# A change to a kernel

A Trainium2 kernel in raw Bass. Each change is traced through the code before it is run; then its result is given, and at the end why.

## The inputs

From the reference program:

~~~python
kernel_name = 'mk_xattn_ffn_d2_seqx_r4_8f49d8'
~~~

The reference program's inputs, by name, type and shape:

~~~text
x: float32 [8, 256, 256]
ctx_768: float32 [8, 256, 192]
mask_BxS_bf1: bool [8, 256]
mask_BxS2_bf1: bool [8, 256]
L0_xattn_Wq: float32 [256, 128]
L0_xattn_Wk: float32 [192, 128]
L0_xattn_Wv: float32 [192, 256]
L0_xattn_W_film_in: float32 [256, 512]
L0_xattn_b_film_in: float32 [512]
L0_xattn_W_film_out: float32 [256, 512]
L0_xattn_b_film_out: float32 [512]
L0_xattn_g_norm_in: float32 [256]
L0_xattn_b_norm_in: float32 [256]
L0_xattn_g_norm_out: float32 [256]
L0_xattn_b_norm_out: float32 [256]
L0_xattn_g_ffn: float32 [256]
L0_xattn_b_ffn: float32 [256]
L0_xattn_W1: float32 [256, 1024]
L0_xattn_b1: float32 [1024]
L0_xattn_W2: float32 [1024, 256]
L0_xattn_b2: float32 [256]
L0_xattn_log_dt: float32 [256]
L0_xattn_A_re: float32 [256, 64]
L0_xattn_A_im: float32 [256, 64]
L0_xattn_C_re: float32 [256, 64]
L0_xattn_C_im: float32 [256, 64]
L0_xattn_D_skip: float32 [256]
L0_xattn_mod_gate: float32 []
L0_ffn_q_nw: float32 [255, 256]
L0_ffn_q_nb: float32 [255]
L0_ffn_q_w1: float32 [256, 256, 16]
L0_ffn_q_b1: float32 [256, 16]
L0_ffn_q_w2: float32 [256, 16, 256]
L0_ffn_q_b2: float32 [256, 256]
L0_ffn_k_nw: float32 [255, 256]
L0_ffn_k_nb: float32 [255]
L0_ffn_k_w1: float32 [256, 256, 16]
L0_ffn_k_b1: float32 [256, 16]
L0_ffn_k_w2: float32 [256, 16, 256]
L0_ffn_k_b2: float32 [256, 256]
L0_ffn_v_nw: float32 [255, 256]
L0_ffn_v_nb: float32 [255]
L0_ffn_v_w1: float32 [256, 256, 16]
L0_ffn_v_b1: float32 [256, 16]
L0_ffn_v_w2: float32 [256, 16, 256]
L0_ffn_v_b2: float32 [256, 256]
L0_ffn_f_nw: float32 [255, 256]
L0_ffn_f_nb: float32 [255]
L0_ffn_f_w1: float32 [256, 256, 16]
L0_ffn_f_b1: float32 [256, 16]
L0_ffn_f_w2: float32 [256, 16, 256]
L0_ffn_f_b2: float32 [256, 256]
L1_xattn_wq: float32 [256, 256]
L1_xattn_bq: float32 [256]
L1_xattn_wk: float32 [192, 256]
L1_xattn_bk: float32 [256]
L1_xattn_wv: float32 [192, 256]
L1_xattn_bv: float32 [256]
L1_xattn_wo: float32 [256, 256]
L1_xattn_bo: float32 [256]
L1_ffn_router_w: float32 [256, 8]
L1_ffn_router_bias: float32 []
L1_ffn_gate_w: float32 [8, 256, 128]
L1_ffn_up_w: float32 [8, 256, 128]
L1_ffn_down_w: float32 [8, 128, 256]
L1_ffn_s_gate_w: float32 [256, 512]
L1_ffn_s_up_w: float32 [256, 512]
L1_ffn_s_down_w: float32 [512, 256]
~~~

## The kernel

This version passes the check below. Parts that the changes do not touch are left out, as marked.

~~~python
from contextlib import ExitStack
import numpy as np
import concourse.bass as bass
from concourse import mybir
ALU = mybir.AluOpType
ACT = mybir.ActivationFunctionType
AX_X = mybir.AxisListType.X
F32 = mybir.dt.float32
BF16 = mybir.dt.bfloat16
I32 = mybir.dt.int32
U8 = mybir.dt.uint8
P = 128
B = 8
S = 256
D = 256
DCTX = 192
CP = DCTX // 2
ST = S // P
DC = D // P
NT = B * ST
# ... lines 21 to 28 left out
NN, NL, LW, DEPTH = 255, 256, 16, 8
# ... lines 30 to 56 left out
def wait_apart(eng, handle, value):
    eng.to_reg(value)
    eng.wait_ge(handle, 1)
    eng.wait_ge(handle, value)
# ... lines 61 to 74 left out
    def mark(self, ins):
        self.n += 1
        ins.then_inc(self.s, 1)
        return self.n
    def wait(self, n=None):
# ... lines 80 to 83 left out
    def wait_apart(self):
        wait_apart(self.eng, self.s, self.base + self.n)
    def end(self):
        assert self.n == self.per, f"the turn has {self.n} steps"
class Core:
    def __init__(self, nc, ctx, dram):
        self.nc, self.ctx, self.dram, self.own = nc, ctx, dram, []
# ... lines 91 to 96 left out
        self.loads = [self.sem("x_loaded"), self.sem("ctx_loaded")]
        self.setup = self.sem("constants_set")
# ... lines 99 to 102 left out
    def sb(self, ctx, name, shape, dt=F32, side="left"):
        return ctx.enter_context(self.nc.sbuf_tensor(name, shape, dt, side=side))
    def shared(self, ctx, name, *parts):
        sizes = [[int(np.prod(shape)) for shape in part] for part in parts]
        whole = self.sb(ctx, name, [P, max(sum(n) for n in sizes)])
        views = []
        for part, n in zip(parts, sizes):
            at = 0
            for shape, k in zip(part, n):
                v = whole[:, at:at + k]
                if len(shape) == 2:
                    v = v.rearrange("p (a b) -> p a b", a=shape[0])
                if len(shape) == 3:
                    v = v.rearrange("p (a b c) -> p a b c", a=shape[0], b=shape[1])
                views.append(v)
                at += k
        return views
    def ps(self, ctx, name, shape, dt=F32):
        return ctx.enter_context(self.nc.psum_tensor(name, shape, dt))
    def sem(self, name):
        handle = self.nc.alloc_semaphore(name=name)
        self.own.append(handle)
        return handle
    def lasting_sem(self, name):
        return self.nc.alloc_semaphore(name=name)
    def phase(self, stage, *args, **kwargs):
        self.own = []
        stage(self, *args, **kwargs)
        self.nc.clear_and_free_semaphores(self.own)
        self.nc.all_engine_barrier()
    def flag(self, name, per=1):
        return Signal(self.sem(name), per)
# ... lines 135 to 145 left out
        def sb(name, shape, dt=F32):
            return core.sb(ctx, "a_" + name, shape, dt)
# ... lines 148 to 194 left out
def first_stage(core, ctx, kr, ki, weights, leaves, tokens):
    nc, dram = core.nc, core.dram
    R = H0 * ST
    HALF = R // 2
    HD = D // 2
    with ExitStack() as own:
        def sb(name, shape, dt=F32):
            return core.sb(own, name, shape, dt)
        def shared(name, *parts):
            return core.shared(own, name, *parts)
# ... lines 205 to 212 left out
        dcr, dci, etop = shared("s4_dC_a_etop", [[HD], [HD]], [[R, TOPK]])
# ... lines 214 to 217 left out
        *tmp, film_t = shared("s4_steps_a_film", [[HD]] * 8, [[DC, D]])
        zr, pair = shared("s4_Z_re_a_pair", [[NCP, HD]], [[HALF, S]])
        zi, xn2, v2 = shared("s4_Z_im_a_third", [[NCP, HD]], [[ST, D], [ST, D]])
        part0, rest = shared("s4_product0_a_rest", [[NA // 2, HD]], [[R, S]])
        part1, prob = shared("s4_product1_a_prob", [[NA // 2, HD]], [[R, S]])
        part = [part0, part1]
        (wr, wi, gr, gi, act1, prod, f_out, spec, yspec, attnT, ctT, x1, xt0, xt1, h, hT, xr,
         out) = shared("s4_tables_a_work",
# ... lines 226 to 236 left out
        st, mv = sb("a_stats", [P, 2, ST, 6]), sb("a_mean_var", [P, 2, ST, 2])
# ... lines 238 to 240 left out
        xnT, qk, score = sb("a_xnT", [P, DC, S]), sb("a_qk", [P, 2, S]), sb("a_score", [P, R, S])
        top = sb("a_top", [P, R, TOPK])
        nmax, einv = sb("a_nmax", [P, R]), sb("a_einv", [P, R])
        pA, pB, pC, pH = (core.ps(own, "a_ps" + n, [P, 2, S]) for n in "ABCH")
        pW = core.ps(own, "a_psW", [P, 4, 2, S])
        pk = pW[0:NA].rearrange("a k h s -> a (k h s)").rearrange("a (d h c) -> a d h c", d=HD, h=2)
        log_in, fields, kdft_in, x_first = (core.sem("s4_" + n) for n in (
            "log_dt_in", "fields_in", "kernel_dft_in", "x_first_in"))
        chain, tables_built, picked = (core.sem("s4_" + n) for n in ("steps", "leaf_tables", "picks"))
        asked, given, g_blank, khalf = (core.sem("s4_" + n) for n in (
            "act_asked", "act_given", "G_blank", "K_half"))
        tables, kdone, kevac, fdone, spectrum_in = (core.sem("s4_" + n) for n in (
            "tables", "k", "k_evac", "f", "spectrum_in"))
        film_set = core.sem("a_film_set")
        sig = core.flag
        masks, bias_cast, bias_rest = (core.sem("a_" + n) for n in ("masks", "bias_cast",
# ... lines 257 to 271 left out
        hT_ps, hT_sb = sig("a_hT_ps"), sig("a_hT_sb")
        up_ps, up_sb = sig("a_up_ps", HC), sig("a_up", HC)
        dn_ps, dn_sb = sig("a_down_ps"), sig("a_down")
        o_var, o_rs, o_sb, done = sig("a_o_var"), sig("a_o_rstd"), sig("a_o"), sig("a_done")
# ... lines 276 to 282 stand in the diff
            return (ksb[NA * q:NA * (q + 1)].rearrange("a (h d) c -> a h d c", h=2)[:, :, d],
                    pk[:, d, :, 2 * q:2 * q + 2].rearrange("a d h c -> a h d c"))
        with nc.Block() as block:
            @block.sync
            def _(sp):
# ... lines 288 to 304 left out
            def _(pool):
                do = Chain(pool, core.sem("a_pool_steps"))
                wide = [P, ST, D]
                def factors(f):
                    q, n = slice(f * ST, (f + 1) * ST), ST
# ... lines 310 to 317 left out
                def next_factors(n):
                    reached_apart(pool, n_var, n)
                    q = slice(n * ST, (n + 1) * ST)
                    do(standard_factors(core, pool, do, tokens.factor[:, q], n_hold[:],
                                        tokens.mv[:, q, 1]))
# ... lines 323 to 334 left out
                def root(n, var, rs, i):
                    reached_apart(pool, var, i)
                    do(rstd_of(pool, do, rstd[:, n, :], mv[:, n, :, 1], half[:, 0:ST]))
                    do(pool.tensor_tensor(off[:, n, :], mv[:, n, :, 0], rstd[:, n, :], ALU.mult))
                    pool.tensor_scalar(off[:, n, :], off[:, n, :], -1.0, None, ALU.mult
                                       ).then_inc(rs.s, 1)
# ... lines 341 to 366 left out
                def step(i):
# ... lines 368 to 371 left out
                    if has(z):
# ... lines 373 to 376 left out
                        root(1, o_var, o_rs, z)
                        reached(pool, o_sb, z)
                        do(pool.tensor_tensor(out[:], out[:], g_out[:].unsqueeze(1)
                                              .to_broadcast(wide), ALU.mult))
# ... lines 381 to 387 stand in the diff
                        pool.tensor_tensor(f_out[:, :, D:2 * D], f_out[:, :, D:2 * D],
                                           xn[m % SLOTS][:], ALU.add).then_inc(xt_pre.s, 1)
                        reached(pool, spec_sb, m)
                        pool.wait_ge(spectrum_in, 2)
# ... lines 392 to 428 left out
                for i in STEPS[1:]:
                    step(i)
            @block.scalar
            def _(act):
                def bias_parts():
# ... lines 434 to 436 left out
                    for r in (slice(32, 64), slice(64, 65)):
# ... lines 438 to 467 left out
                def projected(f):
                    reached(act, xT_ps, f)
                    act.activation(xnT[:], pA[:], ACT.Copy).then_inc(xT_sb.s, 1)
# ... lines 471 to 581 left out
            def _(dve):
                do = Chain(dve, chain)
                def stats(buffer, mean_var, tiles, src, signal):
# ... lines 585 to 622 left out
                def pairs_of(b):
                    reached(dve, taken, b)
                    for n in range(2):
                        q = slice(n * HALF, (n + 1) * HALF)
# ... lines 627 to 632 left out
                def step(i):
                    m, b, e, z = i, i + 1, i - 1, i - 2
                    if has(e):
# ... lines 636 to 644 left out
                        stats(st[:, 0], mv[:, 0], range(ST), lambda t: x_e[:, t, :], h_var)
                    if has(z):
# ... lines 647 to 651 left out
                        stats(st[:, 1], mv[:, 1], range(ST), lambda t: xr[:, t, :], o_var)
# ... lines 653 to 655 left out
                    if has(m):
# ... lines 657 to 663 left out
                                pW[:, t, 0, :], ALU.mult, ALU.mult))
                        do.wait()
                        dve.tensor_tensor(x1[:], x1[:], pW[:, 0:2, 1, :], ALU.add
# ... lines 667 to 673 stand in the diff
                            eight(b, r)
                            take(r, range(R))
                        eight(b, 3)
# ... lines 677 to 685 left out
                def next_stats(n):
                    reached(dve, done, n)
                    released(dve, n_var, n)
                    for t in range(ST):
                        do.mark(dve.bn_stats(n_st[:, t, :], core.x[:, n * ST + t, :]))
                    do.wait_apart()
                    for t in range(ST):
                        last = dve.bn_aggr(tokens.mv[:, n * ST + t, :], n_st[:, t, :])
                    last.then_inc(n_var.s, 1)
                def x_stats(f):
                    stats(x_st, x_mv, range(f * ST, (f + 1) * ST), lambda t: core.x[:, t, :], x_var)
# ... lines 697 to 814 left out
            def _(pe):
# ... lines 816 to 825 left out
                def values(f, g):
                    at = f * S + g * P
# ... lines 828 to 876 left out
                def step(i):
# ... lines 878 to 950 left out
                    if has(f):
# ... lines 952 to 956 left out
                        for c in range(DC):
                            pe.matmul(pB[:, 0, :], wq[:, c, :], xnT[:, c, :], start=(c == 0),
# ... lines 959 to 968 left out
                    if has(f):
# ... lines 970 to 973 left out
                        for t in range(ST):
                            for n in range(H0):
                                r = slice(DH0 * n, DH0 * (n + 1))
                                q = slice(DH0 * n, DH0 * n + 1)
# ... lines 978 to 984 left out
                    if has(m):
# ... lines 986 to 990 left out
                        for t in range(ST):
                            for part in range(2):
                                for k in range(2):
                                    last = pe.matmul(pA[:, t, :],
                                                     idft[:, k, part, t * P:(t + 1) * P],
                                                     yspec[:, part, k * D:(k + 1) * D],
                                                     start=(part == 0 and k == 0),
                                                     stop=(part == 1 and k == 1))
# ... lines 999 to 1004 left out
                for i in STEPS:
                    step(i)
def standard_factors(core, pool, do, out, hold, var):
    do(rstd_of(pool, do, out, var, core.minus_half[:]))
    do(pool.tensor_tensor(hold, var, out, ALU.mult))
    do.mark(pool.tensor_tensor(hold, hold, out, ALU.mult))
    do.wait_apart()
    do(pool.tensor_scalar(hold, hold, D / (D - 1), None, ALU.mult))
    do.mark(pool.tensor_tensor(hold, hold, core.plus_half[:], ALU.pow))
# ... lines 1014 to 1019 stand in the diff
        self.factor = core.sb(ctx, "token_factor", [P, NT])
class Norms:
    def __init__(self, core, ctx, name, kinds, tiles=ST):
        self.core, self.kinds, self.tiles = core, kinds, tiles
        self.st = core.sb(ctx, name + "_stats", [P, tiles, 6])
        self.mv = core.sb(ctx, name + "_mean_var", [P, kinds, tiles, 2])
        self.rstd = core.sb(ctx, name + "_rstd", [P, kinds, tiles])
        self.half = core.sb(ctx, name + "_minus_half", [P, tiles])
        self.var = core.flag(name + "_var", kinds)
        self.rs = core.flag(name + "_rs", kinds)
    def stats(self, dve, do, n, src):
        for t in range(self.tiles):
            do.mark(dve.bn_stats(self.st[:, t, :], src(t)))
        do.wait_apart()
        for t in range(self.tiles):
            last = dve.bn_aggr(self.mv[:, n, t, :], self.st[:, t, :])
        last.then_inc(self.var.s, 1)
    def root(self, pool, do, i, n):
        reached_apart(pool, self.var, i, n + 1)
        rstd_of(pool, do, self.rstd[:, n, :], self.mv[:, n, :, 1], self.half[:]
                ).then_inc(self.rs.s, 1)
    def normal(self, dve, i, n, dst, src):
        reached(dve, self.var, i, n + 1)
        reached(dve, self.rs, i, n + 1)
        for t in range(self.tiles):
            last = dve.tensor_scalar(dst[:, t, :], src(t), self.mv[:, n, t, 0:1],
                                     self.rstd[:, n, t:t + 1], ALU.subtract, ALU.mult)
        return last
GROUP = 8
NG8 = NL // GROUP
PAIRS8 = NG8 // 2
UNITS = NT + NG8 - 1
# ... lines 1052 to 1063 left out
class Leaves:
    def __init__(self, core, ctx):
        self.path = core.sb(ctx, "leaf_path", [P, 2, NL], BF16)
        self.table = core.sb(ctx, "leaf_table", [P, 2, NG8 + 1], BF16)
        self.tri = core.sb(ctx, "earlier_rows", [P, P], BF16)
        self.unit_leaf = core.sb(ctx, "unit_leaf", [P, NG8])
        self.group_no = core.sb(ctx, "group_no", [P, NG8])
# ... lines 1071 to 1074 left out
        self.ints = core.sb(ctx, "leaf_ints", [P, 2 + 4 + NT + 2 * NG8], I32)
        self.power = core.sb(ctx, "word_powers", [P, WORDS], I32)
        self.bit = core.sb(ctx, "word_bits", [P, WORDS])
    def build(self, pool, do):
        do(pool.memset(self.path[:], 0.0))
        for level in range(DEPTH):
            nodes = 1 << level
            for c in range(1 if level < DEPTH - 1 else 2):
                for half, sign in enumerate((-1.0, 1.0)):
                    here = self.path[:, c, :].rearrange("p (a h i) -> p a h i", a=nodes, h=2)
                    here = here[:, :, half, :]
                    do(pool.affine_select(
                        out=here, in_=here, compare_op=ALU.not_equal, fill=sign,
# ... lines 1088 to 1090 left out
        for h in range(2):
            here = self.table[:, h, 0:NG8]
# ... lines 1093 to 1098 left out
        do(pool.affine_select(out=self.tri[:], in_=self.tri[:], compare_op=ALU.is_gt, fill=0.0,
                              base=0, pattern=[[1, P]], channel_multiplier=-1))
# ... lines 1101 to 1103 left out
        here = self.bit[:]
        do(pool.memset(here, 1.0))
        do(pool.affine_select(out=here, in_=here, compare_op=ALU.is_ge, fill=0.0, base=0,
                              pattern=[[-WORD, WORDS]], channel_multiplier=1))
        do(pool.affine_select(out=here, in_=here, compare_op=ALU.is_ge, fill=0.0, base=WORD - 1,
                              pattern=[[WORD, WORDS]], channel_multiplier=-1))
        n = 0
        for width, step, base, by_row in ((2, P, 0, 1), (4, NL, 0, 0), (NT, P, 0, 1),
                                          (NG8, 1, 0, 0), (NG8, P, 0, 1)):
# ... lines 1113 to 1116 left out
    def convert(self, dve, do):
        n = 2 + 4 + NT
        units = self.ints[:, n + NG8:n + 2 * NG8]
        do.mark(dve.tensor_copy(self.table[:, :, NG8], self.ints[:, 0:2]))
# ... lines 1121 to 1124 left out
        do.mark(dve.tensor_copy(self.group_no[:], self.ints[:, n:n + NG8]))
# ... lines 1126 to 1131 left out
class GroupWeights:
    def __init__(self, core, ctx):
        self.w1 = core.sb(ctx, "leaf_w1", [P, DC, NG8 * P])
        self.w2 = core.sb(ctx, "leaf_w2", [P, NG8 * D])
        self.b1 = core.sb(ctx, "leaf_b1", [P, 4, NG8])
# ... lines 1137 to 1141 left out
    def load_pair(self, sp, f, pair):
        at = (f * PAIRS8 + pair) * P
        rows = self.rows[at:at + P]
# ... lines 1145 to 1149 left out
    def load_biases(self, sp):
        for f in range(4):
            at = f * PAIRS8 * P
            rows = self.rows[at:at + PAIRS8 * P, DC * GH:DC * GH + 2]
            sp.dma_start(self.b1[:, f, :].rearrange("p (g c) -> p g c", c=2),
                         rows.rearrange("(g p) c -> p g c", p=P)).then_inc(self.b1_in, 16)
class Places:
    def __init__(self, core, ctx, nf):
        self.groups = core.sb(ctx, f"groups{nf}", [P, nf, NT, NG8], BF16)
        self.earlier = core.sb(ctx, f"earlier_groups{nf}", [P, nf, NT + 1, NG8], BF16)
class Routing:
    NF = 3
    ITEMS = B + 2 * B
    def __init__(self, core, ctx, tokens, leaves, places, rows, leaf_i, nw, xnT, banks):
        self.core, self.tokens, self.leaves = core, tokens, leaves
        self.places, self.rows, self.leaf_i, self.nw, self.xnT = places, rows, leaf_i, nw, xnT
# ... lines 1166 to 1172 stand in the diff
        self.psT = psX[0][:].rearrange("p (c s) -> p c s", c=DC)
        self.psG = psX[1][:, 0:ST * (NG8 + 1)].rearrange("p (t g) -> p t g", t=ST)
        self.psL, self.psS = ([b[:].rearrange("p (c s) -> p c s", c=2) for b in part]
                              for part in (psL, psS))
        self.loaded = [core.sem(f"r_loaded{f}") for f in range(self.NF)]
        (self.ready, self.var, self.rs, self.norm, self.T_ps, self.T_sb, self.L_ps, self.side_sb,
         self.S_ps, self.leaf_sb, self.G_ps, self.G_sb, self.routed, self.leaves_known) = (
            core.sem("r_" + n) for n in ("ready", "var", "factor_out", "norm", "T_ps", "T_sb", "L_ps",
# ... lines 1181 to 1185 left out
    def sync(self, sp):
        dram = self.core.dram
        for n, f in enumerate("qkv"):
            sp.dma_start(self.nw[:, n, :, :], dram[f"L0_ffn_{f}_nwT"]
                         .rearrange("(c p) n -> p c n", p=P)).then_inc(self.loaded[n], 16)
            nbs = dram[f"L0_ffn_{f}_nb"].rearrange("(n a) -> n a", a=1)
            sp.dma_start(self.nb[:, n, 0:1], nbs[0:P]).then_inc(self.loaded[n], 16)
# ... lines 1193 to 1202 stand in the diff
    def act_find(self, act, n):
        act.wait_ge(self.S_ps, n + 1)
        if n >= 2:
# ... lines 1206 to 1208 left out
    def act(self, act):
        for i in range(self.ITEMS + 1):
            if i < B:
                self.act_turned(act, i)
# ... lines 1213 to 1234 stand in the diff
                                     ALU.subtract, ALU.mult)
        last.then_inc(self.norm, 1)
    def dve_sides(self, dve, n):
        f = self.item(n)[1]
        nb = self.nb
        if n == 0 or n == B or n == B + 1:
            dve.wait_ge(self.loaded[f], 16 * 3)
            for c, k in enumerate((P, self.MASKED)):
# ... lines 1243 to 1248 left out
        for c, k in enumerate((P, self.MASKED)):
# ... lines 1250 to 1252 left out
    def dve_take(self, dve, do, n):
# ... lines 1254 to 1256 left out
        at = slice(b * ST, (b + 1) * ST)
        do.mark(dve.tensor_copy(groups[:, f, at, :], self.psG[:, :, 0:NG8]))
        dve.tensor_copy(self.rows[:, at, leaf_at(f)], self.psG[:, :, NG8]).then_inc(self.G_sb, 1)
# ... lines 1260 to 1284 left out
    def pe_logits(self, pe, n):
# ... lines 1286 to 1291 left out
        for c, k in enumerate((P, self.MASKED)):
            for d in range(DC):
                last = pe.matmul(self.psL[n % 2][0:k, c, :], self.nw[:, f, d, c * P:c * P + k],
                                 self.xnT[:, b, d, :], start=(d == 0), stop=(d == DC - 1))
        last.then_inc(self.L_ps, 1)
    def pe_follow(self, pe, n):
# ... lines 1298 to 1300 left out
        for h in range(2):
            for c, k in enumerate((P, self.MASKED)):
# ... lines 1303 to 1315 left out
class LeafBiases:
# ... lines 1317 to 1319 left out
        self.core, self.leaf_i = core, leaf_i
# ... lines 1321 to 1323 left out
    def gather(self, pool, b):
        n = b % self.SLOTS
        for f in range(3):
            for t in range(ST):
                pool.indirect_dma_start(
                    self.slots[n][:, f, t, :], None, self.core.dram["group_b2"],
                    bass.IndirectOffsetOnAxis(self.leaf_i[:, b * ST + t, f:f + 1], 0)
# ... lines 1331 to 1336 left out
class LastBiases:
    def __init__(self, core, leaf_i, weights):
        self.core, self.leaf_i, self.weights = core, leaf_i, weights
        self.added = core.lasting_sem("last_biases_added")
    def pool_ahead(self, pool):
        for t in range(NT):
            pool.indirect_dma_start(
                self.core.x[:, t, :], None, self.core.dram["group_b2"],
                bass.IndirectOffsetOnAxis(self.leaf_i[:, t, 3:4], 0),
                compute_op=ALU.add).then_inc(self.added, 16)
    def sync_ahead(self, sp):
        self.weights.load(sp)
# ... lines 1349 to 1355 stand in the diff
            return core.sb(own, f"{name}_{n}", shape, dt)
        run = [sb(f"start{n}", [P, NG8 // 2 + NG8]) for n in range(2)]
# ... lines 1358 to 1368 stand in the diff
        psX, psH = ([core.ps(own, f"{name}_ps{w}{n}", [P, 512]) for n in range(2)] for w in "XH")
        psY = [core.ps(own, f"{name}_psY{n}", [P, 512]) for n in range(3)]
        psZ = core.ps(own, f"{name}_psZ", [P, 512])
        counted, count_in, ranked, steps_at, words_ps, words_in = (
            core.sem(f"{name}_{n}") for n in ("counted", "count_in", "ranked", "steps_at", "words_ps",
                                              "words_in"))
# ... lines 1375 to 1381 stand in the diff
        route = None
        if tokens:
            route = Routing(core, own, tokens, leaves, places, rows, leaf_i, nw, xnT,
                            (psX, psH, psY[1:3]))
        pair_base = weights.loads
        weights.loads += nf
# ... lines 1388 to 1391 left out
        def last_unit(t):
            return min(t + NG8 - 1, UNITS - 1)
# ... lines 1394 to 1398 left out
        def read_later(eng, found, f, u):
            if f == 0 and u == LATER:
                for k in range(1, nf):
                    found.append(read_words(eng, k))
        def next_group(eng, found, f, u, group):
            if u == 0:
                return 0
            at = u - 1
            bit = eng.alloc_register(f"{name}_bit{f}_{u}")
            here = eng.alloc_register(f"{name}_group{f}_{u}")
            eng.reg_alu(bit, found[f][at // WORD], at % WORD, ALU.logical_shift_right)
            eng.reg_alu(bit, bit, 1, ALU.bitwise_and)
            eng.reg_add(here, group, bit)
            return eng.snap(here, min_val=max(0, u - NT + 1), max_val=min(u, NG8 - 1))
        with nc.Block() as block:
            @block.gpsimd
            def _(pool):
                def place(f):
                    pool.wait_ge(slots_in, f + 1)
                    if route:
                        pool.wait_ge(route.norm, B)
                        pool.wait_ge(route.G_sb, route.ITEMS if f else B)
                    for t in range(NT):
                        pool.indirect_dma_start(
                            core.sorted_x[first + f],
                            bass.IndirectOffsetOnAxis(slot_i[:, f, t:t + 1], 0),
                            rows[:, t, 0:width(first + f)], None).then_inc(placed[f], 16)
                def give_back(f):
                    for t in range(NT):
                        pool.wait_ge(token_in, f * NT + t + 1)
                        pool.wait_ge(y_sb, no(f, last_unit(t)) + 1)
# ... lines 1430 to 1449 stand in the diff
                    n = f * NT + t
                    if t == 0:
                        sp.wait_ge(placed[f], 16 * NT)
                    if n >= RING:
                        sp.wait_ge(x_ps, n - RING + 1)
                        sp.wait_ge(token_in, n - RING + 1)
                    sp.dma_start(xs[n % RING][:, 0:width(first + f)],
                                 core.sorted_x[first + f][t * P:(t + 1) * P, :]
                                 ).then_inc(tile_in[n % RING], 16)
# ... lines 1459 to 1466 left out
                for t in range(RING):
                    tile(0, t)
                for f in range(nf):
                    for t in range(RING, NT):
                        tile(f, t)
                    if f + 1 < nf:
                        for j in range(EARLY):
                            pair(f + 1, j)
                        for t in range(RING):
                            tile(f + 1, t)
                        for j in range(EARLY, PAIRS8):
# ... lines 1478 to 1480 left out
            def _(act):
# ... lines 1482 to 1490 left out
                def fetch(f, u, g):
                    if u < NG8 and u % 2 == 0:
# ... lines 1493 to 1497 left out
                    act.activation(w1[n % 3][:], weights.w1[:, :, bass.ds(g * P, P)], ACT.Copy
                                   ).then_inc(w_sb, 1)
                def activate(f, u, g):
# ... lines 1501 to 1504 left out
                    act.activation(act_h[n % 2][:], psH[n % 2][:, 0:P],
                                   ACT.Gelu if gelu else ACT.Relu,
                                   bias=weights.b1[:, first + f, bass.ds(g, 1)]
# ... lines 1508 to 1519 left out
                for n, (f, u) in enumerate(order):
# ... lines 1521 to 1527 left out
                    elif u + 3 >= UNITS and f + 1 < nf:
                        turned(f + 1, u + 3 - UNITS)
            @block.vector
            def _(dve):
                do = Chain(dve, chain)
                LOW = NG8 // 2
                here = at[:].rearrange("p t g -> p (t g)")
                def starts(f, k):
                    if k == 0:
                        dve.wait_ge(counted, f + 1)
                        dve.tensor_copy(run[0][:, LOW + 1:], psZ[:, 0:NG8 - 1]
                                        ).then_inc(count_in, 1)
                        dve.wait_ge(count_in, f + 1)
                    for n in ((0, 1), (2, 3, 4))[k]:
                        old, new = run[n % 2], run[1 - n % 2]
                        by = 1 << n
                        do(dve.tensor_tensor(new[:, LOW:], old[:, LOW:],
                                             old[:, LOW - by:LOW - by + NG8], ALU.add))
# ... lines 1546 to 1561 left out
                def slots(f, k):
                    if k == 0:
                        dve.wait_ge(ranked, f + 1)
                        ranks = psZ if f else psY[0]
                        do(dve.tensor_tensor(at[:], ranks[:].rearrange("p (t g) -> p t g", g=NG8),
                                             run[1][:, LOW:].unsqueeze(1)
                                             .to_broadcast([P, NT, NG8]), ALU.add))
                        do(dve.tensor_tensor(here, here, places.groups[:, f]
                                             .rearrange("p t g -> p (t g)"), ALU.mult))
                    else:
                        do(dve.tensor_reduce(slot[:, f, :], at[:], AX_X, ALU.add))
                        dve.tensor_copy(slot_i[:, f, :], slot[:, f, :]).then_inc(slots_in, 1)
# ... lines 1574 to 1577 left out
                def rank_later(f, u):
                    if f or nf == 1:
# ... lines 1580 to 1591 left out
                        if u == at_u + 6:
                            slots(k, 1)
                        if u == at_u + 12:
                            pack(k)
# ... lines 1596 to 1603 stand in the diff
                    n = no(f, u)
                    dve.wait_ge(h_act, n + 1)
                    if n >= 2:
                        dve.wait_ge(y_ps, n - 1)
                    dve.scalar_tensor_tensor(hT[n % 2][:], xT[:, DC, bass.ds(g * -P + u * P, P)],
# ... lines 1609 to 1624 stand in the diff
                if route:
                    route.dve_first(dve, do)
                    for i in range(route.ITEMS + 2):
                        if i + 2 < B:
# ... lines 1629 to 1663 left out
                order = [(f, u) for f in range(nf) for u in range(UNITS)]
                for n, (f, u) in enumerate(order):
# ... lines 1666 to 1673 left out
                    elif u + 3 >= UNITS and f + 1 < nf:
# ... lines 1675 to 1679 left out
            def _(pe):
                def turn(f, t):
                    n = f * NT + t
                    pe.wait_ge(tile_in[n % RING], 16 * (n // RING + 1))
                    if n >= 2:
                        pe.wait_ge(x_sb, n - 1)
                    for c in range(DC):
                        pe.transpose(psX[n % 2][:, c * P:(c + 1) * P],
                                     xs[n % RING][:, c * P:(c + 1) * P], core.ident[:])
                    pe.transpose(psX[n % 2][:, DC * P:(DC + 1) * P],
                                 xs[n % RING][:, leaf_at(first + f):leaf_at(first + f) + 1]
# ... lines 1691 to 1798 left out
def token_attention(core, leaves, weights, places, rows, leaf_i, biases):
    nc, dram = core.nc, core.dram
    MASKED, SLOTS4 = 127, 4
    with ExitStack() as own:
        def sb(n, shape, dt=F32):
            return core.sb(own, "t_" + n, shape, dt)
# ... lines 1805 to 1819 left out
        loaded, ready = core.sem("t_loaded"), core.sem("t_ready")
        qkv_in = [core.sem(f"t_qkv_in{n}") for n in range(SLOTS4)]
        whole = core.sem("t_qkv_whole")
        qk_ps, qk_sb = ([core.sem(f"t_{w}{n}") for n in "qk"] for w in ("ps_", "sb_"))
        (s_ps, max_sb, p_sb, pT_ps, pT_sb, o_ps, y_sb, kept, yT_ps, yT_sb, l_ps, side_sb,
         f_ps, leaf_sb, g_ps, g_sb) = (
            core.sem("t_" + n) for n in ("s_ps", "max_sb", "p_sb", "pT_ps", "pT_sb",
                                         "o_ps", "y_sb", "y_kept", "yT_ps", "yT_sb", "l_ps",
                                         "side_sb", "f_ps", "leaf_sb", "g_ps", "g_sb"))
        mchain, ychain, cchain = (core.sem("t_dve_" + n) for n in ("max", "y", "count"))
        QKV = 3 * 16
        with nc.Block() as block:
            @block.sync
            def _(sp):
# ... lines 1834 to 1853 left out
            def _(pool):
# ... lines 1855 to 1859 left out
            def _(act):
# ... lines 1861 to 1895 left out
            def _(dve):
# ... lines 1897 to 1905 left out
                def result(b):
# ... lines 1907 to 1909 left out
                    for t in range(ST):
                        here = rows[:, b * ST + t, 0:D]
# ... lines 1912 to 1940 left out
                def take(b):
                    do = Chain(dve, cchain, b, 3)
                    dve.wait_ge(g_ps, b + 1)
                    at = slice(b * ST, (b + 1) * ST)
                    do.mark(dve.tensor_copy(places.groups[:, 0, at, :], psG[:, :, 0:NG8]))
                    dve.tensor_copy(rows[:, at, leaf_at(3)], psG[:, :, NG8]).then_inc(g_sb, 1)
# ... lines 1947 to 1979 left out
            def _(pe):
# ... lines 1981 to 2079 left out
        def sb(n, shape):
            return core.sb(ctx, "c_" + n, shape, side="right")
# ... lines 2082 to 2102 left out
def second_attention(core, weights, last, ahead):
    nc, dram = core.nc, core.dram
    PAIRS = H1 // 2
    with ExitStack() as own:
        def sb(n, shape, dt=F32):
            return core.sb(own, "c_" + n, shape, dt)
        wq, wk, wv, wo, bq, bk, bv, bo = weights.buffers
        loaded, N_LOADS = weights.loaded, weights.LOADS
        xn, xnT = sb("xn", [P, ST, D]), sb("xnT", [P, DC, S])
# ... lines 2112 to 2123 left out
        ready, blank = core.sem("c_ready"), core.sem("c_blank")
        fetched = [core.sem(f"c_fetched{b}") for b in range(B)]
# ... lines 2126 to 2134 left out
        nchain, dchain, pchain = (core.sem("c_" + n) for n in ("dve_norm", "dve", "pool"))
        READY = 1 + 4
        with nc.Block() as block:
            @block.sync
            def _(sp):
# ... lines 2140 to 2147 left out
            def _(pool):
# ... lines 2149 to 2155 left out
                def front_root(b):
                    do = Chain(pool, pchain, b, 1)
                    reached(pool, norms.var, b)
                    rstd_of(pool, do, norms.rstd[:, 0, :], norms.mv[:, 0, :, 1], norms.half[:]
                            ).then_inc(norms.rs.s, 1)
# ... lines 2161 to 2186 left out
            def _(act):
                def turned_x(b):
                    reached(act, xT_ps, b)
                    act.activation(xnT[:], psY[0][:], ACT.Copy).then_inc(xT_sb.s, 1)
# ... lines 2191 to 2232 left out
            def _(dve):
                def rows_of(b):
                    return lambda t: core.x[:, b * ST + t, :]
                def statistics(b):
# ... lines 2237 to 2245 left out
                    last.then_inc(norms.var.s, 1)
# ... lines 2247 to 2288 left out
                for t in v:
                    dve.memset(t[:], 0.0).then_inc(blank, 1)
                dve.memset(top[:], 0.0).then_inc(blank, 1)
                dve.wait_ge(blank, 3)
                for t in v:
                    dve.memset(t[:, :, :, SUM_ROW:SUM_ROW + 1], 1.0).then_inc(blank, 1)
                statistics(0)
                normalise(0)
                dve.wait_ge(blank, 5)
# ... lines 2298 to 2334 left out
            def _(pe):
# ... lines 2336 to 2344 left out
                def value_product(b):
# ... lines 2346 to 2348 left out
                    for g in range(ST):
                        for k in range(2):
                            at = b * S + g * P
# ... lines 2352 to 2354 left out
                def head_product(out, w, src, n, signal):
                    for c in range(2):
                        at = (2 * n + c) * P
# ... lines 2358 to 2513 left out
MT = 4
MS = MT * P
# ... lines 2516 to 2521 left out
        def sb(n, shape, dt=F32):
            return core.sb(ctx, "m_" + n, shape, dt)
# ... lines 2524 to 2547 left out
def moe(core, weights):
    nc, dram = core.nc, core.dram
    TURNS = B * S // MS
    with ExitStack() as own:
        def sb(n, shape, dt=F32):
            return core.sb(own, "m_" + n, shape, dt)
        gate, up, down, router, bias, lower = weights.buffers
        loaded, N_LOADS = weights.loaded, weights.LOADS
        xn, xnT = sb("xn", [P, MT, D]), sb("xnT", [P, DC, MS])
# ... lines 2557 to 2568 left out
        ready = core.sem("m_ready")
        sig = core.flag
        norm, t_ps, t_sb, r_ps, cen, exps, weights, shared, out_sb = (
# ... lines 2572 to 2575 left out
        stored = core.sem("m_stored")
        nchain, dchain, pchain = core.sem("m_dve_norm"), core.sem("m_dve"), core.sem("m_pool")
        DVE_STEPS, POOL_STEPS = 21, 1
        out = dram["out"].rearrange("b (t p) d -> p (b t) d", p=P)
        with nc.Block() as block:
            @block.sync
            def _(sp):
                with sp.Fori(0, TURNS) as i:
                    reached(sp, out_sb, i)
                    sp.dma_start(out[:, bass.ds(i * MT, MT), :], acc[:]).then_inc(stored, 16)
                sp.wait_ge(stored, 16 * TURNS)
            @block.gpsimd
            def _(pool):
# ... lines 2589 to 2595 left out
            def _(act):
# ... lines 2597 to 2618 left out
            def _(dve):
# ... lines 2620 to 2669 left out
                def step(i, b):
                    do = Chain(dve, dchain, i, DVE_STEPS)
                    product(i, 0)
                    for u in range(NU):
# ... lines 2674 to 2679 left out
                        if u == NH - 1:
                            reached(dve, d_ps, i, NH)
                            dve.wait_ge(stored, 16 * i)
                            dve.tensor_tensor(acc[:], psX[:], core.x[:, bass.ds(i * MT, MT), :],
                                              ALU.add).then_inc(shared.s, 1)
# ... lines 2685 to 2706 left out
            def _(pe):
# ... lines 2708 to 2762 left out
def program(nc, dram):
    with ExitStack() as ctx:
        core = Core(nc, ctx, dram)
        leaf_i = core.sb(ctx, "leaf_rows", [P, NT, 4], I32)
        with ExitStack() as tables:
            leaves = Leaves(core, tables)
            tokens = TokenFactors(core, tables)
# ... lines 2770 to 2774 left out
            with ExitStack() as ffn:
                weights = GroupWeights(core, ffn)
                rows = core.sb(ffn, "token_rows", [P, NT, XW])
                with ExitStack() as gathered:
                    with ExitStack() as placing:
                        places = Places(core, placing, 3)
                        biases = LeafBiases(core, gathered, leaf_i)
                        core.phase(group_products, "gq", 0, 3, leaves, weights, places, rows,
                                   biases, tokens=tokens, leaf_i=leaf_i)
# ... lines 2784 to 2862 left out
~~~

## The check

Each version is built for the chip and then run in the instruction-level simulator with its race detector on. The run must end, and the outputs must be finite and agree with the reference within bounds. A version can fail by a data race, a semaphore race, a deadlock, NaN or inf, wrong values, a read of memory that it has not written, or a refusal by the build. The simulator fills memory that was never written with NaN and refuses most reads of bytes that still belong to an earlier tile.

## Change 1, to the kernel above

~~~diff
--- before.py
+++ after.py
@@ -276,7 +276,7 @@
         n_var = sig("a_next_var")
         def has(n):
             return 0 <= n < B
-        STEPS = range(-2, B + 3)
+        STEPS = range(-2, B + 2)
         scale = float(DH0) ** -0.5
         def k_part(n, q):
             d = slice(n * HD // 2, (n + 1) * HD // 2)
@@ -381,7 +381,7 @@
                         pool.tensor_tensor(x_z, x_z, out[:], ALU.add).then_inc(done.s, 1)
                     if ST <= i + 3 < B:
                         factors(i + 3)
-                    if 0 <= i - 4 < B - 1:
+                    if 0 <= i - 4 < NEXT:
                         next_factors(i - 4)
                     if has(m):
                         reached(pool, fout_sb, m)
@@ -667,7 +667,7 @@
                                           ).then_inc(x1_sb.s, 1)
                     if ST <= i + 3 < B:
                         x_stats(i + 3)
-                    if 0 <= i - 3 < B - 1:
+                    if 0 <= i - 3 < NEXT:
                         next_stats(i - 3)
                     if has(b):
                         for r in (1, 2):
@@ -1014,6 +1014,7 @@
     do.wait_apart()
     do(rstd_of(pool, do, hold, hold, core.minus_half[:]))
     return pool.tensor_tensor(out, out, hold, ALU.mult)
+NEXT = B - 2
 class TokenFactors:
     def __init__(self, core, ctx):
         self.mv = core.sb(ctx, "token_mean_var", [P, NT, 2])
@@ -1166,7 +1167,7 @@
         def sb(n, shape, dt=F32):
             return core.sb(ctx, "r_" + n, shape, dt)
         self.nb = sb("nb", [P, self.NF, 2])
-        self.st, self.hold = sb("stats", [P, ST, 6]), sb("hold", [P, ST])
+        self.st, self.hold = sb("stats", [P, NT - NEXT * ST, 6]), sb("hold", [P, ST])
         self.side = [sb(f"side{n}", [P, 2, S], BF16) for n in range(2)]
         self.leaf = [sb(f"leaf{n}", [P, 2, S], BF16) for n in range(2)]
         psX, psL, psS = banks
@@ -1193,10 +1194,12 @@
             sp.dma_start(self.nb[0:self.MASKED, n, 1:2], nbs[P:NN]).then_inc(self.loaded[n], 16)
     def pool(self, pool):
         do = Chain(pool, self.core.sem("r_pool"))
-        q = slice((B - 1) * ST, NT)
-        wait_apart(pool, self.var, 1)
-        standard_factors(self.core, pool, do, self.tokens.factor[:, q], self.hold[:],
-                         self.tokens.mv[:, q, 1]).then_inc(self.rs, 1)
+        for b in range(NEXT, B):
+            q = slice(b * ST, (b + 1) * ST)
+            wait_apart(pool, self.var, b - NEXT + 1)
+            standard_factors(self.core, pool, do, self.tokens.factor[:, q], self.hold[:],
+                             self.tokens.mv[:, q, 1]).then_inc(self.rs, 1)
+            pool.wait_ge(self.rs, b - NEXT + 1)
     def act_turned(self, act, b):
         act.wait_ge(self.T_ps, b + 1)
         act.activation(self.xnT[:, b], self.psT, ACT.Copy).then_inc(self.T_sb, 1)
@@ -1213,22 +1216,23 @@
             if i:
                 self.act_find(act, i - 1)
     def dve_first(self, dve, do):
-        mv, last_b = self.tokens.mv, (B - 1) * ST
-        for t in range(ST):
-            do.mark(dve.bn_stats(self.st[:, t, :], self.core.x[:, last_b + t, :]))
-        do.wait_apart()
-        for t in range(ST):
-            last = dve.bn_aggr(mv[:, last_b + t, :], self.st[:, t, :])
-        last.then_inc(self.var, 1)
         self.dve_normal(dve, 0)
         self.dve_normal(dve, 1)
+        mv = self.tokens.mv
+        for t in range(NEXT * ST, NT):
+            do.mark(dve.bn_stats(self.st[:, t - NEXT * ST, :], self.core.x[:, t, :]))
+        do.wait_apart()
+        for t in range(NEXT * ST, NT):
+            last = dve.bn_aggr(mv[:, t, :], self.st[:, t - NEXT * ST, :])
+            if t % ST == ST - 1:
+                last.then_inc(self.var, 1)
         self.leaves.convert(dve, do)
         do(dve.memset(self.places.earlier[:, :, 0, :], 0.0))
         do(dve.tensor_copy(self.rows[:, :, TOKEN], self.leaves.token_no[:]))
     def dve_normal(self, dve, b):
-        if b == B - 1:
-            dve.wait_ge(self.var, 1)
-            dve.wait_ge(self.rs, 1)
+        if b >= NEXT:
+            dve.wait_ge(self.var, b - NEXT + 1)
+            dve.wait_ge(self.rs, b - NEXT + 1)
         for n in range(b * ST, (b + 1) * ST):
             last = dve.tensor_scalar(self.rows[:, n, 0:D], self.core.x[:, n, :],
                                      self.tokens.mv[:, n, 0:1], self.tokens.factor[:, n:n + 1],
@@ -1349,7 +1353,7 @@
 def group_products(core, name, first, nf, leaves, weights, places, rows, beside, gelu=False,
                    tokens=None, leaf_i=None):
     nc = core.nc
-    RING, EARLY = 4, 3
+    RING, EARLY = 6, 3
     HALF_K = 0.5 * (P - 1)
     with ExitStack() as own:
         def sb(n, shape, dt=F32):
@@ -1358,11 +1362,16 @@
         reach, below = sb("reach", [P, NG8]), sb("below", [P, 2, NG8])
         passed, step = sb("passed", [P, 2]), sb("step", [P, nf])
         words = sb("words", [1, WORDS, nf], I32)
-        at, slot = sb("at", [P, NT, NG8]), sb("slot", [P, nf, NT])
+        slot = sb("slot", [P, nf, NT])
         slot_i, token_i = sb("slot_i", [P, nf, NT], I32), sb("token_i", [P, nf, NT], I32)
         xs = [sb(f"x{n}", [P, XW]) for n in range(RING)]
         xT, nw = core.shared(own, f"{name}_xT", [[DC + 1, NT * P]], [[3, DC, NN]])
-        y, xnT = core.shared(own, f"{name}_y", [[NT * D]], [[B, DC, S]])
+        if nf > 1:
+            y0, y1, xnT, at = core.shared(own, f"{name}_y", [[NT * D], [NT * D]],
+                                          [[B, DC, S], [NT, NG8]])
+            ys = [y0, y1]
+        else:
+            ys, xnT, at = [sb("y", [P, NT * D])], None, sb("at", [P, NT, NG8])
         w1 = [sb(f"w1_{n}", [P, DC, P]) for n in range(3)]
         act_h = [sb(f"act{n}", [P, P]) for n in range(2)]
         hT = [sb(f"hT{n}", [P, P]) for n in range(2)]
@@ -1375,7 +1384,7 @@
         slots_in, chain = core.sem(name + "_slots_in"), core.sem(name + "_steps")
         placed = [core.sem(f"{name}_placed{f}") for f in range(nf)]
         tile_in = [core.sem(f"{name}_tile_in{n}") for n in range(RING)]
-        stored = [core.sem(f"{name}_stored{t}") for t in range(NT)]
+        stored = [[core.sem(f"{name}_stored{n}_{t}") for t in range(NT)] for n in range(min(nf, 2))]
         x_ps, x_sb, w_sb, h_ps, h_act, h_sb, y_ps, y_sb, blank, token_in = (
             core.sem(f"{name}_{n}") for n in ("x_ps", "x_sb", "w_sb", "h_ps", "h_act", "h_sb",
                                               "y_ps", "y_sb", "blank", "token_in"))
@@ -1430,20 +1439,20 @@
                         pool.indirect_dma_start(
                             core.results[first + f],
                             bass.IndirectOffsetOnAxis(token_i[:, f, t:t + 1], 0),
-                            y[:, t * D:(t + 1) * D], None).then_inc(stored[t], 16)
+                            ys[f % 2][:, t * D:(t + 1) * D], None).then_inc(stored[f % 2][t], 16)
                 if route:
                     route.pool(pool)
-                place(0)
                 for f in range(nf):
-                    if f + 1 < nf:
-                        place(f + 1)
-                    else:
+                    place(f)
+                for f in range(nf):
+                    if f + 1 == nf:
                         if route:
                             pool.wait_ge(route.leaves_known, 1)
                         beside.pool_ahead(pool)
                     give_back(f)
                 for t in range(NT):
-                    pool.wait_ge(stored[t], 16 * nf)
+                    for n, part in enumerate(stored):
+                        pool.wait_ge(part[t], 16 * len(range(n, nf, 2)))
             @block.sync
             def _(sp):
                 def tile(f, t):
@@ -1596,8 +1605,6 @@
                 def token(f, t):
                     n = f * NT + t
                     dve.wait_ge(tile_in[n % RING], 16 * (n // RING + 1))
-                    if f:
-                        dve.wait_ge(stored[t], 16 * f)
                     dve.tensor_copy(token_i[:, f, t:t + 1], xs[n % RING][:, TOKEN:TOKEN + 1]
                                     ).then_inc(token_in, 1)
                 def leaf_only(f, u, g):
@@ -1609,16 +1616,16 @@
                                              leaves.unit_leaf[:, bass.ds(g, 1)], act_h[n % 2][:],
                                              ALU.is_equal, ALU.mult).then_inc(h_sb, 1)
                 def clear(f, t):
-                    if f:
-                        dve.wait_ge(stored[t], 16 * f)
-                    dve.memset(y[:, t * D:(t + 1) * D], 0.0).then_inc(blank, 1)
+                    if f > 1:
+                        dve.wait_ge(stored[f % 2][t], 16 * (f // 2))
+                    dve.memset(ys[f % 2][:, t * D:(t + 1) * D], 0.0).then_inc(blank, 1)
                 def add(f, u, g):
                     n = no(f, u)
                     dve.wait_ge(y_ps, n + 1)
                     if n:
                         dve.wait_ge(y_sb, n)
                     dve.wait_ge(blank, f * NT + tile_needed(u) + 1)
-                    here = y[:, bass.ds(g * -D + u * D, D)]
+                    here = ys[f % 2][:, bass.ds(g * -D + u * D, D)]
                     dve.tensor_tensor(here, psY[n % 3][:, 0:D], here, ALU.add).then_inc(y_sb, 1)
                 for r in run:
                     do(dve.memset(r[:], 0.0))
~~~

### Trace

1. Hunks in order.
- `STEPS` ends at B+1 instead of B+2.
- `next_factors` and `next_stats` stop at `NEXT` = 6 instead of 7.
- `Routing.st` grows to 16 - 12 = 4 tiles.
- `Routing.pool` runs two rounds, b = 6 and 7, on `var`, `rs` and `hold`.
- `dve_first` issues normals 0 and 1 first, then statistics of tiles 12..15. `dve_normal` waits for b >= 6.
- `RING` goes from 4 to 6 (`xs`, `tile_in`).
- `y` becomes `ys`. For nf = 3, `y0, y1` share bytes with `xnT, at`. For nf = 1, `y` and `at` are separate.
- `stored` becomes two rows of 16 semaphores.
- Pool issues every `place` before any `give_back`, and the final waits change.
- `token` loses its `stored` wait, `clear` waits only for f > 1, and `add` uses `ys[f % 2]`.

2. First stage. Do the shorter steps drop work? Steps now run i = -2..9. `has(z)` with z = i - 2 gives z = 7 at i = 9, so the last output is still made. `next_stats(i - 3)` covers n = 0..5 at i = 3..8, and `next_factors(i - 4)` covers n = 0..5 at i = 4..9. Each `next_factors(n)` follows the matching `n_var`. The old i = 10 served only n = 6, which has moved. `NEXT` is a module global defined before `program` runs.

3. Who now makes factors 6 and 7? `dve_first` runs `bn_stats` on t = 12..15 into `st[:, 0..3]`, which fits the four tiles, and `do.wait_apart()` orders them before `bn_aggr`. `var` becomes 1 after t = 13 and 2 after t = 15. The Vector queue is strict FIFO, and both increments come from that queue. Pool waits for 1 and reads `mv[:, 12:14, 1]` while DVE may still write `mv[:, 14]` and `mv[:, 15]`, which are disjoint bytes.

4. Pool reuses `hold` in round two. Could its write meet the last read of round one? The last `tensor_tensor(out, out, hold)` raises `rs`, and `pool.wait_ge(self.rs, b - NEXT + 1)` stands before round two. Closed. On DVE, b = 6 waits `var` 1 and `rs` 1, and b = 7 waits for 2 and 2. These calls come from the loop at i = 4 and i = 5. Pool needs nothing from DVE beyond `var`, issued in `dve_first`, so there is no cycle.

5. Normals 0 and 1 read `mv` tiles 0..3 and their factors, all produced in the previous phase. They wrote `rows` before this change as well, and the statistics touch neither `rows` nor those tiles. The `TOKEN` copy is still issued on DVE ahead of normals 2..7, and `place` waits `norm` >= 8.

6. Overlay offsets in floats: `y0` is 0..4095, `y1` 4096..8191, `xnT` = 8·2·256 = 0..4095, `at` = 16·32 = 4096..4607. So `xnT` still lies only under the first y, as before. `at` lies under `y1` tiles 0 and 1. The `shared` rearrange gives `at` the shape [P, 16, 32], and four names match four views.

7. When is `at` last used, and can `clear(1, 0)` come first? `rank_later` works for k = 1, 2 while f = 0, with `slots(k, 1)` at `at_u + 6` and `pack(k)` at `at_u + 12`, and `read_later` takes those words at f = 0 too. UNITS = 47, so the last `at` read is at u <= 40. The exact call of `clear(1, t)` is left out. Its old form waited on `stored[t]` for f = 0, which needed `y_sb` of unit t + 31, so with the calling lines unchanged it cannot be issued before unit 31. The printed branch for preparing f + 1 is `u + 3 >= UNITS`, that is u >= 44. Both sides are DVE, and the reduce goes through `do(...)`, which waits for completion. The unseen call position leaves a small doubt.

8. Does `y1` need a wait before its first clear? Its only earlier content is `at`. Tile 0 for f = 2 uses `y0`: `clear` waits `stored[0][t]` >= 16·(2 // 2) = 16, the full count of the f = 0 scatter. `add` waits `blank` and `y_sb`. `give_back(1)` reads `y1`, which f = 2 never writes. Each buffer therefore has its reader finished before reuse.

9. The removed `token` wait: it writes `token_i[:, f, t:t+1]`, a column unique to (f, t), so no earlier scatter reads that column. The xs slot is protected by `tile_in`, and the scatter still waits `token_in` for f·16 + t + 1.

10. RING 6. The first reload is n = 6 and waits `x_ps` and `token_in` >= 1; a middle one, n = 21, waits >= 16; the last, n = 47, waits >= 42. Readers wait `tile_in[n % 6]` at 16·(n // 6 + 1), so n = 21 waits 64 on slot 3. Two loads on one slot are never in flight together, since token n has already waited for load n. SP's `tile(1, 5)`, n = 21, needs all 16 tiles of f = 0, exactly what `tile(1, 3)` needed with RING 4. No new head-of-line cycle arises.

11. Pool order. `place(2)` waits `slots_in` 3 before `give_back(0)`. `slots_in` 3 comes from DVE at f = 0. Does DVE reach it without a give-back? The first DVE wait on `stored` is now `clear(2, t)`, and nothing at f = 0 or 1 waits there. `place(2)` also needs `G_sb` >= 24, the same value as `place(1)`. SP's wait on `placed[2]` is only met earlier. There is no deadlock, and separate `sorted_x` and `results` tensors keep the DRAM accesses apart.

12. Final waits: nf = 3 gives row 0 len(range(0, 3, 2)) = 2, so 32, and row 1 gives 16. These match the DMAs for f = 0, 2 and f = 1. nf = 1 has one row, waiting 16. The second DMA on `stored[0][t]` follows `clear(2, t)`'s wait for 16 through `blank` and `y_sb`, so the increments do not mix.

13. Space. nf = 3 grows by 16384 for `y1`, minus 2048 for `at`, plus two `xs` buffers of roughly 1 KiB each, plus 48 for stats: about 16 KiB. Visible large items are leaf weights 65536, `xT` 24576, both ys 32768, x 16384, rows near 16.7 KB, places 6336, `xs` near 6.3 KB, and small items. That is about 180 KB, plus the gathered bias slots at 6144 each, whose count is left out. The Trainium skill's SBUF page gives about 208 KiB usable, or 212992 bytes. Four slots would come to roughly 205 to 207 KB. The total cannot be formed exactly, but nothing shown exceeds the limit. Semaphores grow by 16 + 2 for nf = 3.

14. Legality: the changed vector operands are SBUF views of the same shape and dtype, and `bass.ds` on `ys[f % 2]` keeps its range. Pool touches no PSUM.

15. Weighing. No fault follows from the printed lines. The riskiest new access is `clear(1, 0)` over `at`, closed by DVE order and the `do(...)` around `tensor_reduce`. Next comes the reuse of `y0`, closed by the `stored[f % 2][t]` wait. Space is the remaining doubt, as its sum has unseen terms. The forecast is that the version should pass.

Verdict before the run: it passes the check (chance of passing: 82 in 100).

### Result

The version passed the check. It also gave the right result on a Trainium2 chip.

## Why change 1 passed

A near version failed with a semaphore race:

~~~text
SemaphoreRace: DVE (I-12354) waits for semaphore $143 gq_stored0 >= 16, which can be met by Pool (I-5026) (incremented it to 16) and also by Pool (I-5106) (incremented it to 32): on hardware the wait may pass after either.
~~~

From that version to this one:

~~~diff
--- before.py
+++ after.py
@@ -1385,5 +1385,5 @@
         placed = [core.sem(f"{name}_placed{f}") for f in range(nf)]
         tile_in = [core.sem(f"{name}_tile_in{n}") for n in range(RING)]
-        stored = [core.sem(f"{name}_stored{t}") for t in range(NT)]
+        stored = [[core.sem(f"{name}_stored{n}_{t}") for t in range(NT)] for n in range(min(nf, 2))]
         x_ps, x_sb, w_sb, h_ps, h_act, h_sb, y_ps, y_sb, blank, token_in = (
             core.sem(f"{name}_{n}") for n in ("x_ps", "x_sb", "w_sb", "h_ps", "h_act", "h_sb",
@@ -1440,5 +1440,5 @@
                             core.results[first + f],
                             bass.IndirectOffsetOnAxis(token_i[:, f, t:t + 1], 0),
-                            ys[f % 2][:, t * D:(t + 1) * D], None).then_inc(stored[t], 16)
+                            ys[f % 2][:, t * D:(t + 1) * D], None).then_inc(stored[f % 2][t], 16)
                 if route:
                     route.pool(pool)
@@ -1452,5 +1452,6 @@
                     give_back(f)
                 for t in range(NT):
-                    pool.wait_ge(stored[t], 16 * nf)
+                    for n, part in enumerate(stored):
+                        pool.wait_ge(part[t], 16 * len(range(n, nf, 2)))
             @block.sync
             def _(sp):
@@ -1617,5 +1618,5 @@
                 def clear(f, t):
                     if f > 1:
-                        dve.wait_ge(stored[t], 16 * (f - 1))
+                        dve.wait_ge(stored[f % 2][t], 16 * (f // 2))
                     dve.memset(ys[f % 2][:, t * D:(t + 1) * D], 0.0).then_inc(blank, 1)
                 def add(f, u, g):
~~~

`y0` is reused for f = 2, so `clear(2, t)` must know that the f = 0 scatter has finished reading it. With two buffers, nothing makes the f = 1 scatter of tile t wait for that clear.

The near version counted both scatters on one `stored[t]`. Its DVE wait for 16 could be met by Pool's increment to 16 or by the next one to 32, as the message says of `gq_stored0`. That shared count, with the second increment ordered neither after the wait nor after the first increment, is the rule broken. The Trainium skill's DMA page gives the chip reason: engines finish independently, so a later DMA's early completions can fill an earlier DMA's count.

Here `.then_inc(stored[f % 2][t], 16)` puts f = 0 and f = 2 on row 0 and f = 1 on row 1. The wait `16 * (f // 2)` is 16 on row 0. The f = 2 scatter cannot add early: it follows `clear(2, t)` through `blank`, `add` and `y_sb`. At the end row 0 is awaited at 32 and row 1 at 16.

In the kernel before the change, one buffer protected the shared semaphore: `clear(f, t)` waited for `16 * f`, and scatter f came only after that clear.

The trace in hindsight. The forecast was right. Step 12 decided it: rows of 32 and 16, and the second DMA on `stored[0][t]` ordered behind the clear's wait for 16, "so the increments do not mix". Step 8 gave the matching buffer reuse.

Step 7 rested on left-out lines: the call of `clear(1, t)` and the bound "u <= 40" were not printed, and an earliest unit of 31 does not by itself exclude overlap with `at`. Step 13 left the space sum open, with the number of bias slots guessed. The run settles that the kernel fits and that the checker finds no conflict over `at`.

To carry over. When a single buffer becomes two and DMAs of successive rounds may overlap, check that no later round's DMA can raise the completion semaphore before an earlier round's wait has passed, unless it is ordered after the increments which that wait counts; where one can, give each buffer and tile its own semaphore and recount the waits.
